# Pre-norm linear attention followed by a top-1 mixture-of-experts layer

A Trainium2 kernel in raw Bass, and a series of changes to it. Each change is traced through the code, then its result is given.

The attention half runs as a software pipeline over batches `b`: the Tensor engine does transposes and projections, the Scalar engine exponentials and PSUM copies, the Vector engine feature maps, scaling, residuals and routing, and the GpSimd engine the layer-norm scales. Each token's normalised row, residual row, probability and row number are scattered by expert into `rows_dram`. The Vector engine turns the expert counts into `tile_expert` and `tile_start`, one entry for each of `SLOT_TILES` tiles of 128 rows. Each tile is then loaded into `slot`, transposed, multiplied by its expert's weights through `w1_st`, `hid` and `w2_sb`, and scattered to `out` by row number. Every hand-over between engines, and most within one, is ordered by a counted semaphore.

## The inputs

The reference program's inputs, by name, type and shape:

~~~text
L0_attn_x: float32 [4, 512, 128]
L0_attn_wq: float32 [128, 128]
L0_attn_bq: float32 [128]
L0_attn_wk: float32 [128, 128]
L0_attn_bk: float32 [128]
L0_attn_wv: float32 [128, 128]
L0_attn_bv: float32 [128]
L0_attn_wo: float32 [128, 128]
L0_attn_bo: float32 [128]
L0_ffn_Wr: float32 [128, 8]
L0_ffn_W1: float32 [8, 128, 512]
L0_ffn_b1: float32 [8, 512]
L0_ffn_W2: float32 [8, 512, 128]
L0_ffn_b2: float32 [8, 128]
~~~

## The kernel

This version passes the check below.

~~~python
from contextlib import ExitStack
import concourse.bass as bass
from concourse import mybir
F32 = mybir.dt.float32
F16 = mybir.dt.float16
BF16 = mybir.dt.bfloat16
I32 = mybir.dt.int32
U32 = mybir.dt.uint32
ALU = mybir.AluOpType
ACT = mybir.ActivationFunctionType
AX_X = mybir.AxisListType.X
P = 128
HEADS = 16
LN_EPS = 1e-5
DEN_EPS = 1e-6
WARM_START = 14
WARM_ROUTING = 42
WARM_FIRST = 4
WARM_LAST = (3, 6, 10, 1, 3, 5)
VEC = 2
def preln_linear_attention_moe(nc, x, wq, bq, wk, bk, wv, bv, wo, bo, Wr, W1, b1, W2, b2, out):
    B, N, D = x.shape
    E, _, F = W1.shape
    assert D == P and N % P == 0 and F % P == 0
    J = N // P
    T = B * J
    TOK = B * N
    HD = D // HEADS
    FC = F // P
    SLOT_TILES = T + E - 1
    RING = 4
    W1_RING = 6
    SHIFT = 7
    PROB, NUMBER = D, D + 1
    TAIL = D + 4
    ROW = D + TAIL
    REGION = TOK + P
    NV = D + 1
    ND = D + HEADS
    CNT = J * E
    SKIP = 2 * TOK
    assert P == 1 << SHIFT
    with ExitStack() as ctx:
        def sb(name, shape, dt=F32):
            return ctx.enter_context(nc.sbuf_tensor(name, shape, dt))
        def ps(name, shape, dt=F32):
            return ctx.enter_context(nc.psum_tensor(name, shape, dt))
        def sem(name):
            return ctx.enter_context(nc.semaphore(name))
        rows_dram = nc.dram_tensor("routed_rows", [(E + 1) * REGION, ROW], F32, kind="Internal").ap()
        x_sb = sb("x_sb", [P, T, D])
        wq_sb = sb("wq_sb", [P, D])
        wkv_sb = sb("wkv_sb", [P, 2 * D])
        wo_sb = sb("wo_sb", [P, D])
        wr_sb = sb("wr_sb", [P, E])
        w2_sb = [sb(f"w2_sb{c}", [P, E, D]) for c in range(FC)]
        b1_rows = sb("b1_rows", [E * FC, P])
        b1_sb = sb("b1_sb", [P, E * FC])
        b2_sb = sb("b2_sb", [P, E * D])
        bias_in = sb("bias_in", [P, 4 * D])
        bias_b = sb("bias_b", [P, 4 * D])
        bias_hi = sb("bias_hi", [P, 4 * D], BF16)
        bias_rest = sb("bias_rest", [P, 4 * D])
        bias_mid = sb("bias_mid", [P, 4 * D], BF16)
        part_mask = sb("part_mask", [P, 1])
        part_step = sb("part_step", [P, 2])
        bias_rows = sb("bias_rows", [P, 4 * D], BF16)
        ident = sb("ident", [P, P])
        head_mask = sb("head_mask", [P, D])
        head_sel = sb("head_sel", [P, HEADS])
        before = sb("before", [P, P], F16)
        ones16 = sb("ones16", [P, P], F16)
        ones_bf = sb("ones_bf", [P, N], BF16)
        region = sb("region", [P, J, E])
        tile_row0 = sb("tile_row0", [P, SLOT_TILES])
        tile_no = sb("tile_no", [P, SLOT_TILES, E - 1])
        ones_e = sb("ones_e", [P, E])
        pad_rows = sb("pad_rows", [P, ROW])
        minus_half = sb("minus_half", [P, J])
        st1 = sb("st1", [P, T, 6])
        mv1 = sb("mv1", [P, T, 2])
        ve1 = sb("ve1", [P, T])
        nm1 = sb("nm1", [P, T])
        rs1 = sb("rs1", [P, T])
        nmr1 = sb("nmr1", [P, T])
        xn = sb("xn", [P, T, D])
        xnT = sb("xnT", [P, T, D])
        e_q = sb("e_q", [P, 2, N])
        qT = sb("qT", [P, B, N])
        e_k = sb("e_k", [P, 2 * J, D])
        k_sb = sb("k_sb", [P, T, D])
        v_sb = sb("v_sb", [P, T, NV])
        kvd = sb("kvd", [P, B, ND])
        den = sb("den", [P, T, HEADS])
        zed = sb("zed", [P, T, HEADS])
        sc = sb("sc", [P, T, D])
        scT = sb("scT", [P, T, D])
        st2 = sb("st2", [P, T, 6])
        mv2 = sb("mv2", [P, T, 2])
        ve2 = sb("ve2", [P, T])
        nm2 = sb("nm2", [P, T])
        rs2 = sb("rs2", [P, T])
        rows = sb("rows", [P, T, ROW])
        hT = sb("hT", [P, T, D])
        lmax = sb("lmax", [P, T])
        lm = sb("lm", [P, T, E])
        pick = sb("pick", [P, T, E])
        first = sb("first", [P, T])
        onehot = sb("onehot", [P, T, E], F16)
        total = sb("total", [P, B, E], F16)
        ex = sb("ex", [P, T, E])
        exsum = sb("exsum", [P, T])
        rk_m = sb("rk_m", [P, T, E])
        rank = sb("rank", [P, T])
        slot_at = sb("slot_at", [P, T], I32)
        count_up = sb("count_up", [P, E], I32)
        tiles_e = sb("tiles_e", [P, E], I32)
        tiles_incl = sb("tiles_incl", [P, E])
        past = sb("past", [P, SLOT_TILES, E - 1])
        tile_expert = sb("tile_expert", [P, SLOT_TILES + 1], I32)
        step_e = sb("step_e", [P, 2, E - 1])
        stepped = sb("stepped", [P, 2, SLOT_TILES, E - 1])
        stepped_n = sb("stepped_n", [P, 2, SLOT_TILES])
        start_own = sb("start_own", [P, SLOT_TILES])
        last_first = sb("last_first", [P, 1])
        tile_start = sb("tile_start", [P, SLOT_TILES + 1], I32)
        again = sb("again", [P, SLOT_TILES])
        skip_row = sb("skip_row", [P, SLOT_TILES], I32)
        part_no = sb("part_no", [P, 1])
        slot = sb("slot", [P, SLOT_TILES, ROW])
        tT = sb("tT", [P, RING, P])
        w1_st = sb("w1_st", [P, W1_RING, F])
        hid = sb("hid", [P, 2, FC, P])
        yb = sb("yb", [P, 2, D])
        pair23 = ps("bank23", [P, 2, 512])
        pair56 = ps("bank56", [P, 2, 512])
        bank = {i: ps(f"bank{i}", [P, 512]) for i in (0, 1, 4, 7)}
        bank |= {2: pair23[:, 0], 3: pair23[:, 1], 5: pair56[:, 0], 6: pair56[:, 1]}
        xnT_ps = bank[0]
        att_ps = bank[1]
        q_ps = bank[1]
        kv_ps = pair23[:].rearrange("p a (j c) -> p (a j) c", j=2)
        ks_ps = bank[4]
        hT_ps = bank[4]
        nd_ps = pair56[:].rearrange("p a (j c) -> p (a j) c", j=2)
        scT_ps = bank[7]
        lg_ps = bank[7][:, 0:J * E]
        rk_ps = bank[0][:, 0:J * E]
        b1_ps = bank[5]
        cnt_ps = bank[0]
        warm_ps = bank[2]
        tT_ps = [bank[0], bank[4]]
        hid_ps = [bank[2], bank[3]]
        y_ps = [bank[5], bank[6]]
        x_in = [sem(f"x_in{b}") for b in range(B)]
        wq_in, wkv_in, bias_in_s, wo_in, wr_in = sem("wq_in"), sem("wkv_in"), sem("bias_in_s"), sem("wo_in"), sem("wr_in")
        b1_in, b2_in, w2_in = sem("b1_in"), sem("b2_in"), sem("w2_in")
        w1_in = [sem(f"w1_in{k}") for k in range(W1_RING)]
        pool_set, pool_const = sem("pool_set"), sem("pool_const")
        masks_s, xnv_s, dve_const, bias_ch, bias_done = sem("masks_s"), sem("xnv_s"), sem("dve_const"), sem("bias_ch"), sem("bias_done")
        st1_s, mv1_s, ve1_s, rs1_s, nmr1_s, xn_s = sem("st1_s"), sem("mv1_s"), sem("ve1_s"), sem("rs1_s"), sem("nmr1_s"), sem("xn_s")
        xnT_mm, xnT_s = sem("xnT_mm"), sem("xnT_s")
        q_mm, eq_s, q_s = sem("q_mm"), sem("eq_s"), sem("q_s")
        kv_mm, ek_s, k_s, v_s = sem("kv_mm"), sem("ek_s"), sem("k_s"), sem("v_s")
        ks_mm, kvd_s = sem("ks_mm"), sem("kvd_s")
        nd_mm, den_s, zed_s, sc_s = sem("nd_mm"), sem("den_s"), sem("zed_s"), sem("sc_s")
        scT_mm, scT_s = sem("scT_mm"), sem("scT_s")
        att_mm, x1_s = sem("att_mm"), sem("x1_s")
        st2_s, mv2_s, ve2_s, rs2_s, h_s = sem("st2_s"), sem("mv2_s"), sem("ve2_s"), sem("rs2_s"), sem("h_s")
        hT_mm, hT_s = sem("hT_mm"), sem("hT_s")
        lg_mm, lmax_s, lm_s, pick_s, first_s, onehot_s, total_s = (sem("lg_mm"), sem("lmax_s"), sem("lm_s"), sem("pick_s"),
                                                                  sem("first_s"), sem("onehot_s"), sem("total_s"))
        ex_s, exsum_s, prob_s = sem("ex_s"), sem("exsum_s"), sem("prob_s")
        rk_mm, rkm_s, rank_s, slot_at_s, number_s = sem("rk_mm"), sem("rkm_s"), sem("rank_s"), sem("slot_at_s"), sem("number_s")
        rows_out, pads_out = sem("rows_out"), sem("pads_out")
        cnt_mm, route_ch, tile_expert_s, tile_start_s = (sem("cnt_mm"), sem("route_ch"), sem("tile_expert_s"),
                                                         sem("tile_start_s"))
        b1_mm, b1_s = sem("b1_mm"), sem("b1_s")
        slot_in = [sem(f"slot_in{i}") for i in range(SLOT_TILES)]
        y_out = sem("y_out")
        tT_mm, tT_s = sem("tT_mm"), sem("tT_s")
        hid_mm, hid_s, y_mm, yb_s, y_s = sem("hid_mm"), sem("hid_s"), sem("y_mm"), sem("yb_s"), sem("y_s")
        block = ctx.enter_context(nc.Block())
        x_v = x.rearrange("b (p j) d -> b p j d", j=J)
        out_flat = out.rearrange("b n d -> (b n) d")
        def tiles(b):
            return slice(b * J, (b + 1) * J)
        def tile_values(engine, table, top):
            return nc.values_load_multi_w_load_instructions(
                table[0:1, 0:SLOT_TILES], engines=[engine], min_val=0, max_val=top,
                skip_runtime_bounds_check_because="sums of counts of tokens and tiles, which the shapes bound")[1]
        @block.sync
        def _(sp):
            sp.dma_start(x_sb[:, tiles(0), :], x_v[0]).then_inc(x_in[0], 16)
            sp.dma_start(x_sb[:, tiles(1), :], x_v[1]).then_inc(x_in[1], 16)
            for i, bias in enumerate((bq, bk, bv, bo)):
                sp.dma_start(bias_in[:, i * D:(i + 1) * D], bias.partition_broadcast(P)).then_inc(bias_in_s, 16)
            for b in range(2, B):
                sp.dma_start(x_sb[:, tiles(b), :], x_v[b]).then_inc(x_in[b], 16)
            sp.dma_start(wo_sb[:], wo).then_inc(wo_in, 16)
            sp.dma_start(wr_sb[:], Wr).then_inc(wr_in, 16)
            sp.dma_start(b1_rows[:], b1.rearrange("e (c p) -> (e c) p", p=P)).then_inc(b1_in, 16)
            for c in range(FC):
                sp.dma_start(w2_sb[c][:], W2[:, c * P:(c + 1) * P, :].rearrange("e p d -> p e d")).then_inc(w2_in, 16)
            sp.dma_start(b2_sb[:], b2.rearrange("e d -> (e d)").partition_broadcast(P)).then_inc(b2_in, 16)
            sp.wait_ge(number_s, 2)
            sp.dma_start(rows_dram.rearrange("(r n) c -> r n c", n=REGION)[0:E, REGION - P:, :].rearrange("r p c -> p r c"),
                         pad_rows[:].unsqueeze(1).broadcast_to([P, E, ROW])).then_inc(pads_out, 16)
            w1_rows = W1.rearrange("e d f -> (e d) f")
            def stage_w1(i):
                if i >= W1_RING:
                    sp.wait_ge(hid_mm, i - W1_RING + 1)
                sp.dma_start(w1_st[:, i % W1_RING, :], w1_rows[bass.ds(expert[i] * D, D), :])\
                    .then_inc(w1_in[i % W1_RING], 16)
            sp.wait_ge(tile_expert_s, 1)
            expert = tile_values(mybir.EngineType.SP, tile_expert, E - 1)
            stage_w1(0)
            stage_w1(1)
            sp.wait_ge(tile_start_s, 1)
            at = tile_values(mybir.EngineType.SP, tile_start, (E + 1) * REGION - P)
            sp.wait_ge(pads_out, 16)
            sp.wait_ge(rows_out, 16 * T)
            for i in range(SLOT_TILES):
                sp.dma_start(slot[:, i, :], rows_dram[bass.ds(at[i], P), :]).then_inc(slot_in[i], 16)
                if i + 2 < SLOT_TILES:
                    stage_w1(i + 2)
            sp.wait_ge(y_out, 16 * SLOT_TILES)
        @block.gpsimd
        def _(pool):
            n = [0]
            def cleared(ins):
                n[0] += 1
                ins.then_inc(pool_set, 1)
                pool.wait_ge(pool_set, n[0])
            def select(t, pattern, cm, op, fill, base=0):
                return pool.affine_select(out=t, in_=t, compare_op=op, fill=fill, base=base, pattern=pattern,
                                          channel_multiplier=cm)
            cleared(pool.memset(ident[:], 0.0))
            select(ident[:], [[-1, P]], 1, ALU.not_equal, 1.0).then_inc(pool_const, 1)
            pool.memset(minus_half[:], -0.5).then_inc(pool_const, 1)
            cleared(pool.memset(part_mask[:], 1.0))
            select(part_mask[:], [[0, 1]], -1, ALU.is_ge, 0.0, base=2).then_inc(masks_s, 1)
            cleared(pool.memset(part_step[:], -1.0))
            select(part_step[:], [[-1, 2]], 1, ALU.is_ge, 0.0, base=-1).then_inc(masks_s, 1)
            def ln_scale(b, mv_s, mv, ve_s, ve, nm, rs_s, rs):
                pool.wait_ge(mv_s, J * (b + 1))
                pool.tensor_scalar(ve[:, tiles(b)], mv[:, tiles(b), 1], LN_EPS, None, ALU.add).then_inc(ve_s, 1)
                pool.tensor_scalar(nm[:, tiles(b)], mv[:, tiles(b), 0], -1.0, None, ALU.mult).then_inc(ve_s, 1)
                pool.wait_ge(ve_s, 2 * (b + 1))
                pool.tensor_tensor(rs[:, tiles(b)], ve[:, tiles(b)], minus_half[:], ALU.pow).then_inc(rs_s, 1)
                pool.wait_ge(rs_s, b + 1)
            def ln1(b):
                ln_scale(b, mv1_s, mv1, ve1_s, ve1, nm1, rs1_s, rs1)
                pool.tensor_tensor(nmr1[:, tiles(b)], nm1[:, tiles(b)], rs1[:, tiles(b)], ALU.mult).then_inc(nmr1_s, 1)
            def ln2(b):
                if b == B - 1:
                    pool.wait_ge(ve2_s, 2 * (b + 1))
                    pool.tensor_tensor(rs2[:, tiles(b)], ve2[:, tiles(b)], minus_half[:], ALU.pow).then_inc(rs2_s, 1)
                    return
                ln_scale(b, mv2_s, mv2, ve2_s, ve2, nm2, rs2_s, rs2)
                for t in range(b * J, (b + 1) * J):
                    pool.tensor_scalar(rows[:, t, 0:D], rows[:, t, D:2 * D], nm2[:, t:t + 1], rs2[:, t:t + 1],
                                       ALU.add, ALU.mult).then_inc(h_s, 1)
            def scatter_rows(b):
                pool.wait_ge(slot_at_s, b + 1)
                pool.wait_ge(prob_s, b + 1)
                pool.wait_ge(h_s, J * (b + 1))
                for t in range(b * J, (b + 1) * J):
                    pool.indirect_dma_start(
                        out=rows_dram, out_offset=bass.IndirectOffsetOnAxis(ap=slot_at[:, t:t + 1].bitcast(U32), axis=0),
                        in_=rows[:, t, :], in_offset=None, bounds_check=(E + 1) * REGION - 1, oob_is_err=False)\
                        .then_inc(rows_out, 16)
            def scatter_output(i):
                pool.wait_ge(y_s, i + 1)
                pool.indirect_dma_start(
                    out=out_flat,
                    out_offset=bass.IndirectOffsetOnAxis(ap=slot[:, i, D + NUMBER:D + NUMBER + 1].bitcast(U32), axis=0),
                    in_=slot[:, i, D:2 * D], in_offset=None, bounds_check=TOK - 1, oob_is_err=False)\
                    .then_inc(y_out, 16)
            ln1(0)
            cleared(pool.memset(head_mask[:], 1.0))
            hm = head_mask[:].rearrange("p (h e) -> p h e", e=HD)
            cleared(select(hm, [[-HD, HEADS], [0, HD]], 1, ALU.is_ge, 0.0))
            cleared(select(hm, [[HD, HEADS], [0, HD]], -1, ALU.is_ge, 0.0, base=HD - 1))
            cleared(pool.memset(head_sel[:], 1.0))
            cleared(select(head_sel[:], [[-HD, HEADS]], 1, ALU.is_ge, 0.0))
            select(head_sel[:], [[HD, HEADS]], -1, ALU.is_ge, 0.0, base=HD - 1).then_inc(pool_const, 1)
            ln1(1)
            cleared(pool.memset(before[:], 1.0))
            select(before[:], [[1, P]], -1, ALU.is_gt, 0.0).then_inc(pool_const, 1)
            pool.iota(region[:], pattern=[[0, J], [-1, E]], base=E, channel_multiplier=0,
                      allow_small_or_imprecise_dtypes=True).then_inc(pool_const, 1)
            ln1(2)
            ln1(3)
            pool.wait_ge(dve_const, 6)
            pool.iota(rows[:, :, D + NUMBER].bitcast(I32), pattern=[[N, B], [1, J]], base=0, channel_multiplier=J)\
                .then_inc(number_s, 1)
            pool.iota(pad_rows[:, D + NUMBER:D + NUMBER + 1].bitcast(I32), pattern=[[0, 1]], base=SKIP,
                      channel_multiplier=0).then_inc(number_s, 1)
            pool.iota(tile_row0[:], pattern=[[P, SLOT_TILES]], base=E * REGION, channel_multiplier=0,
                      allow_small_or_imprecise_dtypes=True).then_inc(pool_const, 1)
            pool.iota(part_no[:], pattern=[[0, 1]], base=0, channel_multiplier=1,
                      allow_small_or_imprecise_dtypes=True).then_inc(pool_const, 1)
            pool.iota(tile_no[:], pattern=[[1, SLOT_TILES], [0, E - 1]], base=0, channel_multiplier=0,
                      allow_small_or_imprecise_dtypes=True).then_inc(pool_const, 1)
            pool.wait_ge(number_s, 1)
            ln2(0)
            ln2(1)
            scatter_rows(0)
            ln2(2)
            scatter_rows(1)
            ln2(3)
            scatter_rows(2)
            scatter_rows(3)
            for i in range(SLOT_TILES):
                scatter_output(i)
        @block.scalar
        def _(act):
            act.dma_start(wq_sb[:], wq).then_inc(wq_in, 16)
            act.dma_start(wkv_sb[:, 0:D], wk).then_inc(wkv_in, 16)
            act.dma_start(wkv_sb[:, D:2 * D], wv).then_inc(wkv_in, 16)
            act.preload_act_table(ACT.Exp)
            def normalise(b):
                act.wait_ge(x_in[b], 16)
                act.wait_ge(nmr1_s, b + 1)
                for t in range(b * J, (b + 1) * J - (VEC if b == 0 else 0)):
                    act.activation(xn[:, t, :], x_sb[:, t, :], ACT.Identity, bias=nmr1[:, t:t + 1],
                                   scale=rs1[:, t:t + 1]).then_inc(xn_s, 1)
            def copy_xnT(b):
                act.wait_ge(xnT_mm, b + 1)
                act.copy(xnT[:, tiles(b), :], xnT_ps[:].rearrange("p (j d) -> p j d", j=J)).then_inc(xnT_s, 1)
            def exp_q(b):
                act.wait_ge(q_mm, b + 1)
                act.activation(e_q[:, b % 2, :], q_ps[:], ACT.Exp, bias=-1.0).then_inc(eq_s, 1)
            def exp_k_copy_v(b):
                for h in range(2):
                    act.wait_ge(kv_mm, 2 * b + h + 1)
                    ts = slice(b * J + 2 * h, b * J + 2 * h + 2)
                    kv = kv_ps[:, 2 * h:2 * h + 2, :]
                    es = slice(b % 2 * J + 2 * h, b % 2 * J + 2 * h + 2)
                    act.activation(e_k[:, es, :], kv[:, :, 0:D], ACT.Exp, bias=-1.0).then_inc(ek_s, 1)
                    act.copy(v_sb[:, ts, 0:D], kv[:, :, D:2 * D]).then_inc(v_s, 1)
            def copy_scT(b):
                act.wait_ge(scT_mm, b + 1)
                act.copy(scT[:, tiles(b), :], scT_ps[:].rearrange("p (j d) -> p j d", j=J)).then_inc(scT_s, 1)
            def copy_hT(b):
                act.wait_ge(hT_mm, b + 1)
                act.copy(hT[:, tiles(b), :], hT_ps[:].rearrange("p (j d) -> p j d", j=J)).then_inc(hT_s, 1)
            def exp_logits(b):
                act.wait_ge(lm_s, b + 1)
                act.activation(ex[:, tiles(b), :], lm[:, tiles(b), :], ACT.Exp).then_inc(ex_s, 1)
            normalise(0)
            for s in range(B + 2):
                if s < B:
                    copy_xnT(s)
                    if s + 1 < B:
                        normalise(s + 1)
                if 3 <= s <= B:
                    exp_logits(s - 3)
                if s < B:
                    exp_q(s)
                    exp_k_copy_v(s)
                if 1 <= s <= B:
                    copy_scT(s - 1)
                if s >= 2:
                    copy_hT(s - 2)
                if s == B:
                    exp_logits(s - 2)
            exp_logits(B - 1)
            act.wait_ge(b1_mm, 1)
            act.copy(b1_sb[:], b1_ps[:, 0:E * FC]).then_inc(b1_s, 1)
            act.preload_act_table(ACT.Gelu)
            act.wait_ge(tile_expert_s, 1)
            expert = tile_values(mybir.EngineType.Activation, tile_expert, E - 1)
            def copy_tT(i):
                act.wait_ge(tT_mm, i + 1)
                act.copy(tT[:, i % RING, :], tT_ps[i % 2][:, 0:P]).then_inc(tT_s, 1)
            def gelu(i):
                act.wait_ge(hid_mm, i + 1)
                for c in range(FC):
                    act.activation(hid[:, i % 2, c, :], hid_ps[i % 2][:, c * P:(c + 1) * P], ACT.Gelu,
                                   bias=b1_sb[:, bass.ds(expert[i] * FC + c, 1)]).then_inc(hid_s, 1)
            copy_tT(0)
            copy_tT(1)
            gelu(0)
            for i in range(SLOT_TILES):
                if i + 2 < SLOT_TILES:
                    copy_tT(i + 2)
                if i + 1 < SLOT_TILES:
                    gelu(i + 1)
        @block.vector
        def _(dve):
            dve.memset(ones_bf[:], 1.0).then_inc(dve_const, 1)
            dve.memset(ones16[:], 1.0).then_inc(dve_const, 1)
            dve.memset(ones_e[:], 1.0).then_inc(dve_const, 1)
            dve.memset(v_sb[:, :, D:NV], 1.0).then_inc(dve_const, 1)
            dve.memset(rows[:, :, 2 * D:ROW], 0.0).then_inc(dve_const, 1)
            dve.memset(pad_rows[:], 0.0).then_inc(dve_const, 1)
            def moments(t0, src, st_s, st, mv_s, mv):
                for t in range(t0, t0 + J):
                    dve.bn_stats(st[:, t, :], src[:, t, :]).then_inc(st_s, 1)
                for t in range(t0, t0 + J):
                    dve.wait_ge(st_s, t + 1)
                    dve.bn_aggr(mv[:, t, :], st[:, t, :]).then_inc(mv_s, 1)
            def moments1(b):
                dve.wait_ge(x_in[b], 16)
                moments(b * J, x_sb, st1_s, st1, mv1_s, mv1)
            def bias_parts():
                c = [0]
                def step(ins):
                    c[0] += 1
                    ins.then_inc(bias_ch, 1)
                    dve.wait_ge(bias_ch, c[0])
                dve.wait_ge(bias_in_s, 64)
                dve.wait_ge(masks_s, 2)
                dve.tensor_scalar(bias_b[:, 2 * D:], bias_in[:, 2 * D:], part_mask[:], None, ALU.mult)\
                    .then_inc(bias_ch, 1)
                c[0] += 1
                step(dve.tensor_scalar(bias_b[:, 0:2 * D], bias_in[:, 0:2 * D], 1.0, part_mask[:], ALU.add, ALU.mult))
                step(dve.tensor_copy(bias_hi[:], bias_b[:]))
                step(dve.scalar_tensor_tensor(out=bias_rest[:], in0=bias_hi[:], scalar=part_step[:, 0:1],
                                              in1=bias_b[:], op0=ALU.mult, op1=ALU.add))
                step(dve.tensor_copy(bias_mid[:], bias_rest[:]))
                dve.scalar_tensor_tensor(out=bias_rows[:], in0=bias_mid[:], scalar=part_step[:, 1:2],
                                         in1=bias_rest[:], op0=ALU.mult, op1=ALU.add).then_inc(bias_done, 1)
            def feature_q(b):
                dve.wait_ge(eq_s, b + 1)
                dve.scalar_tensor_tensor(out=qT[:, b, :], in0=e_q[:, b % 2, :], scalar=1.0, in1=q_ps[:], op0=ALU.min,
                                         op1=ALU.max).then_inc(q_s, 1)
            def feature_k(b):
                for h in range(2):
                    ts = slice(b * J + 2 * h, b * J + 2 * h + 2)
                    es = slice(b % 2 * J + 2 * h, b % 2 * J + 2 * h + 2)
                    kv = kv_ps[:, 2 * h:2 * h + 2, :]
                    dve.wait_ge(v_s, 2 * b + h + 1)
                    dve.scalar_tensor_tensor(out=k_sb[:, ts, :], in0=e_k[:, es, :], scalar=1.0, in1=kv[:, :, 0:D],
                                             op0=ALU.min, op1=ALU.max).then_inc(k_s, 1)
            def head_blocks(b):
                dve.wait_ge(ks_mm, b + 1)
                if b == 0:
                    dve.wait_ge(pool_const, 3)
                dve.tensor_tensor(kvd[:, b, 0:D], ks_ps[:, 0:D], head_mask[:], ALU.mult).then_inc(kvd_s, 1)
                dve.tensor_scalar(kvd[:, b, D:ND], head_sel[:], ks_ps[:, D:NV], None, ALU.mult).then_inc(kvd_s, 1)
            def attend(b):
                dve.wait_ge(nd_mm, b + 1)
                dve.tensor_scalar(den[:, tiles(b), :], nd_ps[:, :, D:ND], DEN_EPS, None, ALU.add).then_inc(den_s, 1)
                dve.wait_ge(den_s, b + 1)
                dve.reciprocal(zed[:, tiles(b), :], den[:, tiles(b), :]).then_inc(zed_s, 1)
                dve.wait_ge(zed_s, b + 1)
                dve.tensor_tensor(sc[:, tiles(b), :].rearrange("p j (h e) -> p j h e", e=HD),
                                  nd_ps[:, :, 0:D].rearrange("p j (h e) -> p j h e", e=HD),
                                  zed[:, tiles(b), :].unsqueeze(3).broadcast_to([P, J, HEADS, HD]), ALU.mult)\
                    .then_inc(sc_s, 1)
            def residual(b):
                dve.wait_ge(att_mm, b + 1)
                dve.tensor_tensor(rows[:, tiles(b), D:2 * D], att_ps[:].rearrange("p (j d) -> p j d", j=J),
                                  x_sb[:, tiles(b), :], ALU.add).then_inc(x1_s, 1)
                dve.wait_ge(x1_s, b + 1)
                moments(b * J, rows[:, :, D:2 * D], st2_s, st2, mv2_s, mv2)
            def last_scales(b):
                dve.wait_ge(mv2_s, J * (b + 1))
                dve.tensor_scalar(ve2[:, tiles(b)], mv2[:, tiles(b), 1], LN_EPS, None, ALU.add).then_inc(ve2_s, 1)
                dve.tensor_scalar(nm2[:, tiles(b)], mv2[:, tiles(b), 0], -1.0, None, ALU.mult).then_inc(ve2_s, 1)
            def last_rows(b):
                dve.wait_ge(ve2_s, 2 * (b + 1))
                dve.wait_ge(rs2_s, b + 1)
                for t in range(b * J, (b + 1) * J):
                    dve.tensor_scalar(rows[:, t, 0:D], rows[:, t, D:2 * D], nm2[:, t:t + 1], rs2[:, t:t + 1],
                                      ALU.add, ALU.mult).then_inc(h_s, 1)
            def route(b):
                ts = tiles(b)
                lg = lg_ps.rearrange("p (j e) -> p j e", j=J)
                dve.wait_ge(lg_mm, b + 1)
                dve.tensor_reduce(lmax[:, ts], lg, AX_X, ALU.max).then_inc(lmax_s, 1)
                dve.wait_ge(lmax_s, b + 1)
                dve.tensor_tensor(lm[:, ts, :], lg, lmax[:, ts].unsqueeze(2).broadcast_to([P, J, E]), ALU.subtract)\
                    .then_inc(lm_s, 1)
                dve.wait_ge(lm_s, b + 1)
                if b == 0:
                    dve.wait_ge(pool_const, 5)
                dve.scalar_tensor_tensor(out=pick[:, ts, :], in0=lm[:, ts, :], scalar=0.0, in1=region[:],
                                         op0=ALU.is_equal, op1=ALU.mult).then_inc(pick_s, 1)
                dve.wait_ge(pick_s, b + 1)
                dve.tensor_reduce(first[:, ts], pick[:, ts, :], AX_X, ALU.max).then_inc(first_s, 1)
                dve.wait_ge(first_s, b + 1)
                dve.tensor_tensor(onehot[:, ts, :], region[:], first[:, ts].unsqueeze(2).broadcast_to([P, J, E]),
                                  ALU.is_equal).then_inc(onehot_s, 1)
                dve.wait_ge(onehot_s, b + 1)
                with nc.allow_low_precision(reason="counts up to the tiles of a batch"):
                    dve.tensor_reduce(total[:, b, :], onehot[:, ts, :].rearrange("p j e -> p e j"), AX_X, ALU.add)\
                        .then_inc(total_s, 1)
            def top_probability(b):
                dve.wait_ge(ex_s, b + 1)
                dve.tensor_reduce(exsum[:, tiles(b)], ex[:, tiles(b), :], AX_X, ALU.add).then_inc(exsum_s, 1)
                dve.wait_ge(exsum_s, b + 1)
                dve.reciprocal(rows[:, tiles(b), 2 * D], exsum[:, tiles(b)]).then_inc(prob_s, 1)
            def slots(b):
                ts = tiles(b)
                if b < B - 1:
                    dve.wait_ge(rk_mm, b + 1)
                dve.tensor_tensor(rk_m[:, ts, :], rk_ps.rearrange("p (j e) -> p j e", j=J),
                                  onehot[:, ts, :], ALU.mult).then_inc(rkm_s, 1)
                dve.wait_ge(rkm_s, b + 1)
                dve.tensor_reduce(rank[:, ts], rk_m[:, ts, :], AX_X, ALU.add).then_inc(rank_s, 1)
                dve.wait_ge(rank_s, b + 1)
                dve.scalar_tensor_tensor(out=slot_at[:, ts], in0=first[:, ts], scalar=float(REGION), in1=rank[:, ts],
                                         op0=ALU.mult, op1=ALU.add).then_inc(slot_at_s, 1)
            moments1(0)
            moments1(1)
            dve.wait_ge(nmr1_s, 1)
            for t in range(J - VEC, J):
                dve.tensor_scalar(xn[:, t, :], x_sb[:, t, :], rs1[:, t:t + 1], nmr1[:, t:t + 1], ALU.mult, ALU.add)\
                    .then_inc(xnv_s, 1)
            bias_parts()
            for b in range(2, B):
                moments1(b)
            for s in range(B + 2):
                if 1 <= s <= B:
                    head_blocks(s - 1)
                if 3 <= s <= B:
                    route(s - 3)
                if s < B:
                    feature_q(s)
                if 1 <= s <= B:
                    attend(s - 1)
                if s < B:
                    feature_k(s)
                if 3 <= s <= B:
                    top_probability(s - 3)
                    slots(s - 3)
                if 1 <= s <= B:
                    residual(s - 1)
                if s == B:
                    last_scales(B - 1)
                if s >= B:
                    route(s - 2)
                if s == B:
                    last_rows(B - 1)
                    top_probability(B - 2)
                    slots(B - 2)
            top_probability(B - 1)
            c = [0]
            def step(ins):
                c[0] += 1
                ins.then_inc(route_ch, 1)
                dve.wait_ge(route_ch, c[0])
            dve.wait_ge(pool_const, 8)
            dve.wait_ge(cnt_mm, 1)
            cnt = cnt_ps[:, CNT:CNT + E]
            slots(B - 1)
            step(dve.tensor_scalar(count_up[:], cnt, float(P - 1), None, ALU.add))
            step(dve.tensor_scalar(tiles_e[:], count_up[:], SHIFT, None, ALU.logical_shift_right))
            dve.scalar_tensor_tensor(out=step_e[:, 1, :], in0=cnt[:, 1:E], scalar=float(P - 1 - REGION),
                                     in1=count_up[:, 0:E - 1], op0=ALU.add, op1=ALU.subtract).then_inc(route_ch, 1)
            c[0] += 1
            step(dve.tensor_tensor_scan(tiles_incl[:], ones_e[:], tiles_e[:], 0.0, ALU.mult, ALU.add))
            step(dve.tensor_tensor(past[:], tile_no[:],
                                   tiles_incl[:, 0:E - 1].unsqueeze(1).broadcast_to([P, SLOT_TILES, E - 1]), ALU.is_ge))
            with nc.allow_low_precision(reason="whole numbers up to the number of experts"):
                dve.tensor_reduce(tile_expert[:, 0:SLOT_TILES], past[:], AX_X, ALU.add).then_inc(tile_expert_s, 1)
            dve.tensor_scalar(last_first[:], count_up[:, 0:1], float(E * REGION - P - (P - 1)), None, ALU.add)\
                .then_inc(route_ch, 1)
            c[0] += 1
            step(dve.tensor_scalar(step_e[:, 0, :], tiles_e[:, 0:E - 1], float(-P), float(-REGION), ALU.mult, ALU.add))
            step(dve.tensor_tensor(stepped[:], past[:].unsqueeze(1).broadcast_to([P, 2, SLOT_TILES, E - 1]),
                                   step_e[:].unsqueeze(2).broadcast_to([P, 2, SLOT_TILES, E - 1]), ALU.mult))
            step(dve.tensor_reduce(stepped_n[:], stepped[:], AX_X, ALU.add))
            step(dve.tensor_tensor(start_own[:], stepped_n[:, 0, :], tile_row0[:], ALU.add))
            dve.scalar_tensor_tensor(out=tile_start[:, 0:SLOT_TILES], in0=stepped_n[:, 1, :], scalar=last_first[:],
                                     in1=start_own[:], op0=ALU.add, op1=ALU.min).then_inc(tile_start_s, 1)
            step(dve.scalar_tensor_tensor(out=again[:], in0=stepped_n[:, 1, :], scalar=last_first[:], in1=start_own[:],
                                          op0=ALU.add, op1=ALU.subtract))
            step(dve.tensor_scalar(again[:], again[:], part_no[:], 0.0, ALU.add, ALU.is_lt))
            step(dve.tensor_scalar(skip_row[:], again[:], float(SKIP), None, ALU.mult))
            dve.wait_ge(tile_expert_s, 1)
            expert = tile_values(mybir.EngineType.DVE, tile_expert, E - 1)
            def output_rows(i):
                dve.wait_ge(y_mm, i + 1)
                dve.tensor_tensor(yb[:, i % 2, :], y_ps[i % 2][:, 0:D], b2_sb[:, bass.ds(expert[i] * D, D)], ALU.add)\
                    .then_inc(yb_s, 1)
                at = slot[:, i, D + NUMBER:D + NUMBER + 1].bitcast(I32)
                dve.tensor_tensor(at, at, skip_row[:, i:i + 1], ALU.max)
                dve.wait_ge(yb_s, i + 1)
                dve.scalar_tensor_tensor(out=slot[:, i, D:2 * D], in0=yb[:, i % 2, :],
                                         scalar=slot[:, i, D + PROB:D + PROB + 1], in1=slot[:, i, D:2 * D],
                                         op0=ALU.mult, op1=ALU.add).then_inc(y_s, 1)
            dve.wait_ge(b2_in, 16)
            for i in range(SLOT_TILES):
                dve.wait_ge(slot_in[i], 16)
                output_rows(i)
        @block.tensor
        def _(pe):
            def normalised_T(b):
                if b == 0:
                    pe.wait_ge(pool_const, 1)
                else:
                    pe.wait_ge(xnT_s, b)
                for j in range(J):
                    if b:
                        pe.wait_ge(xn_s, b * J + j + 1 - VEC)
                    elif j < J - VEC:
                        pe.wait_ge(xn_s, j + 1)
                    else:
                        pe.wait_ge(xnv_s, j + 1 - (J - VEC))
                    last = pe.transpose(xnT_ps[:, j * P:(j + 1) * P], xn[:, b * J + j, :], ident[:])
                last.then_inc(xnT_mm, 1)
            def product_ks(b):
                pe.wait_ge(k_s, 2 * (b + 1))
                pe.wait_ge(v_s, 2 * (b + 1))
                if b == 0:
                    pe.wait_ge(dve_const, 6)
                if b >= 2:
                    pe.wait_ge(hT_s, b - 1)
                for j in range(J):
                    t = b * J + j
                    last = pe.matmul(ks_ps[:, 0:NV], k_sb[:, t, :], v_sb[:, t, :], start=j == 0, stop=j == J - 1)
                last.then_inc(ks_mm, 1)
            def product_q(b):
                pe.wait_ge(xnT_s, b + 1)
                if b == 0:
                    pe.wait_ge(wq_in, 16)
                elif b >= 2:
                    pe.wait_ge(x1_s, b - 1)
                else:
                    pe.wait_ge(q_s, b)
                pe.matmul(q_ps[:], wq_sb[:], xnT[:, tiles(b), :].rearrange("p j d -> p (j d)"), start=True, stop=False)
                if b == 0:
                    pe.wait_ge(bias_done, 1)
                pe.matmul(q_ps[:], bias_rows[:, 0:D], ones_bf[:], start=False, stop=True).then_inc(q_mm, 1)
            def product_kv(b):
                if b == 0:
                    pe.wait_ge(wkv_in, 32)
                else:
                    pe.wait_ge(k_s, 2 * b)
                    pe.wait_ge(v_s, 2 * b)
                for j in range(J):
                    dst = kv_ps[:, j, :]
                    pe.matmul(dst, xnT[:, b * J + j, :], wkv_sb[:], start=True, stop=False)
                    last = pe.matmul(dst, ones_bf[:, 0:P], bias_rows[:, D:3 * D], start=False, stop=True)
                    if j % 2:
                        last.then_inc(kv_mm, 1)
            def product_nd(b):
                pe.wait_ge(q_s, b + 1)
                pe.wait_ge(kvd_s, 2 * (b + 1))
                if b >= 1:
                    pe.wait_ge(sc_s, b)
                for j in range(J):
                    last = pe.matmul(nd_ps[:, j, 0:ND], qT[:, b, j * P:(j + 1) * P],
                                     kvd[:, b, :], start=True, stop=True)
                last.then_inc(nd_mm, 1)
            def scores_T(b):
                pe.wait_ge(sc_s, b + 1)
                if b >= 2:
                    pe.wait_ge(lm_s, b - 1)
                for j in range(J):
                    last = pe.transpose(scT_ps[:, j * P:(j + 1) * P], sc[:, b * J + j, :], ident[:])
                last.then_inc(scT_mm, 1)
            def rows_T(b):
                pe.wait_ge(kvd_s, 2 * min(b + 2, B))
                for j in range(J):
                    pe.wait_ge(h_s, b * J + j + 1)
                    last = pe.transpose(hT_ps[:, j * P:(j + 1) * P], rows[:, b * J + j, 0:D], ident[:])
                last.then_inc(hT_mm, 1)
            def product_o(b):
                pe.wait_ge(scT_s, b + 1)
                pe.wait_ge(q_s, min(b + 2, B))
                if b == 0:
                    pe.wait_ge(wo_in, 16)
                for j in range(J):
                    dst = att_ps[:, j * D:(j + 1) * D]
                    pe.matmul(dst, scT[:, b * J + j, :], wo_sb[:], start=True, stop=False)
                    last = pe.matmul(dst, ones_bf[:, 0:P], bias_rows[:, 3 * D:4 * D], start=False, stop=True)
                last.then_inc(att_mm, 1)
            def logits(b):
                pe.wait_ge(hT_s, b + 1)
                pe.wait_ge(scT_s, min(b + 2, B))
                if b == B - 1:
                    pe.wait_ge(lm_s, b)
                if b == 0:
                    pe.wait_ge(wr_in, 16)
                for j in range(J):
                    last = pe.matmul(lg_ps[:, j * E:(j + 1) * E], hT[:, b * J + j, :], wr_sb[:], start=True, stop=True)
                last.then_inc(lg_mm, 1)
            def rank_sums(b):
                if b == 0:
                    pe.wait_ge(pool_const, 4)
                pe.wait_ge(onehot_s, b + 1)
                pe.wait_ge(xnT_s, B)
                if b >= 1:
                    pe.wait_ge(rkm_s, b)
                pe.wait_ge(total_s, b + 1)
                t0 = b * J
                rk = rk_ps
                pe.matmul(rk, before[:], onehot[:, tiles(b), :].rearrange("p j e -> p (j e)"), start=True, stop=False)
                for a in range(b):
                    pe.matmul(rk.rearrange("p (j e) -> p j e", e=E), ones16[:],
                              total[:, a:a + 1, :].broadcast_to([P, J, E]), start=False, stop=False)
                for j in range(J - 1):
                    last = pe.matmul(rk[:, (j + 1) * E:].rearrange("p (j e) -> p j e", e=E), ones16[:],
                                     onehot[:, t0 + j:t0 + j + 1, :].broadcast_to([P, J - 1 - j, E]), start=False,
                                     stop=j == J - 2)
                if b < B - 1:
                    last.then_inc(rk_mm, 1)
                    return
                for a in range(B):
                    last = pe.matmul(cnt_ps[:, CNT:CNT + E], ones16[:], total[:, a, :], start=a == 0, stop=a == B - 1)
                last.then_inc(cnt_mm, 1)
            def keep_warm(n):
                for _ in range(n):
                    pe.matmul(warm_ps[:], ones_bf[:, 0:P], ones_bf[:], start=True, stop=True)
            pe.wait_ge(dve_const, 1)
            keep_warm(WARM_START)
            for s in range(B + 2):
                if s < B:
                    normalised_T(s)
                if s == 0:
                    keep_warm(WARM_FIRST)
                if 1 <= s <= B:
                    product_ks(s - 1)
                if s < B:
                    product_q(s)
                if s == B:
                    keep_warm(WARM_LAST[0])
                if 1 <= s <= B:
                    product_nd(s - 1)
                if s < B:
                    product_kv(s)
                if 3 <= s <= B:
                    rank_sums(s - 3)
                if s == B:
                    keep_warm(WARM_LAST[1])
                if 1 <= s <= B:
                    scores_T(s - 1)
                if s >= 2:
                    rows_T(s - 2)
                if 1 <= s <= B:
                    product_o(s - 1)
                if s == B + 1:
                    keep_warm(WARM_LAST[4])
                if s >= 2:
                    logits(s - 2)
                if s == B:
                    keep_warm(WARM_LAST[2])
                    rank_sums(B - 2)
                    keep_warm(WARM_LAST[3])
            pe.wait_ge(b1_in, 16)
            pe.wait_ge(sc_s, B)
            pe.transpose(b1_ps[:, 0:E * FC], b1_rows[:], ident[0:E * FC, 0:E * FC]).then_inc(b1_mm, 1)
            keep_warm(WARM_LAST[5])
            rank_sums(B - 1)
            keep_warm(WARM_ROUTING)
            pe.wait_ge(tile_expert_s, 1)
            expert = tile_values(mybir.EngineType.PE, tile_expert, E - 1)
            def slots_T(i):
                if i >= 2:
                    pe.wait_ge(tT_s, i - 1)
                pe.wait_ge(slot_in[i], 16)
                pe.transpose(tT_ps[i % 2][:, 0:P], slot[:, i, 0:D], ident[:]).then_inc(tT_mm, 1)
            def hidden(i):
                pe.wait_ge(tT_s, i + 1)
                pe.wait_ge(w1_in[i % W1_RING], 16 * (i // W1_RING + 1))
                if i >= 2:
                    pe.wait_ge(hid_s, (i - 1) * FC)
                for c in range(FC):
                    last = pe.matmul(hid_ps[i % 2][:, c * P:(c + 1) * P], w1_st[:, i % W1_RING, c * P:(c + 1) * P],
                                     tT[:, i % RING, :], start=True, stop=True)
                last.then_inc(hid_mm, 1)
            def down(i):
                if i == 0:
                    pe.wait_ge(w2_in, 16 * FC)
                pe.wait_ge(hid_s, (i + 1) * FC)
                if i >= 2:
                    pe.wait_ge(yb_s, i - 1)
                for c in range(FC):
                    last = pe.matmul(y_ps[i % 2][:, 0:D], hid[:, i % 2, c, :],
                                     w2_sb[c][:].rearrange("p e d -> p (e d)")[:, bass.ds(expert[i] * D, D)],
                                     start=c == 0, stop=c == FC - 1)
                last.then_inc(y_mm, 1)
            pe.wait_ge(b1_s, 1)
            slots_T(0)
            slots_T(1)
            hidden(0)
            for i in range(SLOT_TILES):
                if i + 2 < SLOT_TILES:
                    slots_T(i + 2)
                if i + 1 < SLOT_TILES:
                    hidden(i + 1)
                down(i)
_INS = ['L0_attn_x', 'L0_attn_wq', 'L0_attn_bq', 'L0_attn_wk', 'L0_attn_bk', 'L0_attn_wv', 'L0_attn_bv', 'L0_attn_wo',
        'L0_attn_bo', 'L0_ffn_Wr', 'L0_ffn_W1', 'L0_ffn_b1', 'L0_ffn_W2', 'L0_ffn_b2']
def kernel(**inputs):
    import numpy as _np
    import concourse.bacc as _bacc
    from concourse import mybir as _mybir
    from concourse.bass_utils import run_bass_kernel_spmd as _run
    nc = _bacc.Bacc("TRN2", target_bir_lowering=False, num_devices=1)
    arrays, args = {}, []
    for name in _INS:
        a = _np.ascontiguousarray(inputs[name])
        arrays[f"in_{name}_dram"] = a
        args.append(nc.dram_tensor(f"in_{name}_dram", a.shape, _mybir.dt.from_np(a.dtype), kind="ExternalInput").ap())
    shape = inputs['L0_attn_x'].shape
    args.append(nc.dram_tensor("out_0_dram", shape, _mybir.dt.float32, kind="ExternalOutput").ap())
    preln_linear_attention_moe(nc, *args)
    r = _run(nc, [arrays], core_ids=[0])
    return r.results[0]["out_0_dram"]
~~~

## The check

Each version is built for the chip and then run in the instruction-level simulator with its race detector on. The run must end, and the outputs must be finite and agree with the reference within bounds. A version can fail by a data race (a PSUM bank conflict among them), a semaphore race, a deadlock, NaN or inf, wrong values, a read of memory that it has not written, or a refusal by the build. The simulator fills memory that was never written with NaN and refuses most reads of bytes that still belong to an earlier tile.

## Change 1, to the kernel above

~~~diff
--- before.py
+++ after.py
@@ -53,6 +53,7 @@
         wkv_sb = sb("wkv_sb", [P, 2 * D])
         wo_sb = sb("wo_sb", [P, D])
         wr_sb = sb("wr_sb", [P, E])
+        w1_sb = sb("w1_sb", [P, E, F])
         w2_sb = [sb(f"w2_sb{c}", [P, E, D]) for c in range(FC)]
         b1_rows = sb("b1_rows", [E * FC, P])
         b1_sb = sb("b1_sb", [P, E * FC])
@@ -154,8 +155,7 @@
         y_ps = [bank[5], bank[6]]
         x_in = [sem(f"x_in{b}") for b in range(B)]
         wq_in, wkv_in, bias_in_s, wo_in, wr_in = sem("wq_in"), sem("wkv_in"), sem("bias_in_s"), sem("wo_in"), sem("wr_in")
-        b1_in, b2_in, w2_in = sem("b1_in"), sem("b2_in"), sem("w2_in")
-        w1_in = [sem(f"w1_in{k}") for k in range(W1_RING)]
+        b1_in, b2_in, w1_in, w2_in = sem("b1_in"), sem("b2_in"), sem("w1_in"), sem("w2_in")
         pool_set, pool_const = sem("pool_set"), sem("pool_const")
         masks_s, xnv_s, dve_const, bias_ch, bias_done = sem("masks_s"), sem("xnv_s"), sem("dve_const"), sem("bias_ch"), sem("bias_done")
         st1_s, mv1_s, ve1_s, rs1_s, nmr1_s, xn_s = sem("st1_s"), sem("mv1_s"), sem("ve1_s"), sem("rs1_s"), sem("nmr1_s"), sem("xn_s")
@@ -178,7 +178,7 @@
         b1_mm, b1_s = sem("b1_mm"), sem("b1_s")
         slot_in = [sem(f"slot_in{i}") for i in range(SLOT_TILES)]
         y_out = sem("y_out")
-        tT_mm, tT_s = sem("tT_mm"), sem("tT_s")
+        tT_mm, tT_s, w1_s = sem("tT_mm"), sem("tT_s"), sem("w1_s")
         hid_mm, hid_s, y_mm, yb_s, y_s = sem("hid_mm"), sem("hid_s"), sem("y_mm"), sem("yb_s"), sem("y_s")
         block = ctx.enter_context(nc.Block())
         x_v = x.rearrange("b (p j) d -> b p j d", j=J)
@@ -200,30 +200,21 @@
             sp.dma_start(wo_sb[:], wo).then_inc(wo_in, 16)
             sp.dma_start(wr_sb[:], Wr).then_inc(wr_in, 16)
             sp.dma_start(b1_rows[:], b1.rearrange("e (c p) -> (e c) p", p=P)).then_inc(b1_in, 16)
+            for h in range(2):
+                es = slice(h * E // 2, (h + 1) * E // 2)
+                sp.dma_start(w1_sb[:, es, :], W1[es].rearrange("e d f -> d e f")).then_inc(w1_in, 16)
             for c in range(FC):
                 sp.dma_start(w2_sb[c][:], W2[:, c * P:(c + 1) * P, :].rearrange("e p d -> p e d")).then_inc(w2_in, 16)
             sp.dma_start(b2_sb[:], b2.rearrange("e d -> (e d)").partition_broadcast(P)).then_inc(b2_in, 16)
             sp.wait_ge(number_s, 2)
             sp.dma_start(rows_dram.rearrange("(r n) c -> r n c", n=REGION)[0:E, REGION - P:, :].rearrange("r p c -> p r c"),
                          pad_rows[:].unsqueeze(1).broadcast_to([P, E, ROW])).then_inc(pads_out, 16)
-            w1_rows = W1.rearrange("e d f -> (e d) f")
-            def stage_w1(i):
-                if i >= W1_RING:
-                    sp.wait_ge(hid_mm, i - W1_RING + 1)
-                sp.dma_start(w1_st[:, i % W1_RING, :], w1_rows[bass.ds(expert[i] * D, D), :])\
-                    .then_inc(w1_in[i % W1_RING], 16)
-            sp.wait_ge(tile_expert_s, 1)
-            expert = tile_values(mybir.EngineType.SP, tile_expert, E - 1)
-            stage_w1(0)
-            stage_w1(1)
             sp.wait_ge(tile_start_s, 1)
             at = tile_values(mybir.EngineType.SP, tile_start, (E + 1) * REGION - P)
             sp.wait_ge(pads_out, 16)
             sp.wait_ge(rows_out, 16 * T)
             for i in range(SLOT_TILES):
                 sp.dma_start(slot[:, i, :], rows_dram[bass.ds(at[i], P), :]).then_inc(slot_in[i], 16)
-                if i + 2 < SLOT_TILES:
-                    stage_w1(i + 2)
             sp.wait_ge(y_out, 16 * SLOT_TILES)
         @block.gpsimd
         def _(pool):
@@ -571,9 +562,14 @@
             step(dve.scalar_tensor_tensor(out=again[:], in0=stepped_n[:, 1, :], scalar=last_first[:], in1=start_own[:],
                                           op0=ALU.add, op1=ALU.subtract))
             step(dve.tensor_scalar(again[:], again[:], part_no[:], 0.0, ALU.add, ALU.is_lt))
-            step(dve.tensor_scalar(skip_row[:], again[:], float(SKIP), None, ALU.mult))
+            dve.tensor_scalar(skip_row[:], again[:], float(SKIP), None, ALU.mult).then_inc(route_ch, 1)
             dve.wait_ge(tile_expert_s, 1)
             expert = tile_values(mybir.EngineType.DVE, tile_expert, E - 1)
+            def stage_w1(i):
+                if i >= W1_RING:
+                    dve.wait_ge(hid_mm, i - W1_RING + 1)
+                dve.tensor_copy(w1_st[:, i % W1_RING, :],
+                                w1_sb[:].rearrange("p e f -> p (e f)")[:, bass.ds(expert[i] * F, F)]).then_inc(w1_s, 1)
             def output_rows(i):
                 dve.wait_ge(y_mm, i + 1)
                 dve.tensor_tensor(yb[:, i % 2, :], y_ps[i % 2][:, 0:D], b2_sb[:, bass.ds(expert[i] * D, D)], ALU.add)\
@@ -584,8 +580,13 @@
                 dve.scalar_tensor_tensor(out=slot[:, i, D:2 * D], in0=yb[:, i % 2, :],
                                          scalar=slot[:, i, D + PROB:D + PROB + 1], in1=slot[:, i, D:2 * D],
                                          op0=ALU.mult, op1=ALU.add).then_inc(y_s, 1)
+            dve.wait_ge(w1_in, 32)
+            for i in range(W1_RING):
+                stage_w1(i)
             dve.wait_ge(b2_in, 16)
             for i in range(SLOT_TILES):
+                if i + W1_RING < SLOT_TILES:
+                    stage_w1(i + W1_RING)
                 dve.wait_ge(slot_in[i], 16)
                 output_rows(i)
         @block.tensor
@@ -758,7 +759,7 @@
                 pe.transpose(tT_ps[i % 2][:, 0:P], slot[:, i, 0:D], ident[:]).then_inc(tT_mm, 1)
             def hidden(i):
                 pe.wait_ge(tT_s, i + 1)
-                pe.wait_ge(w1_in[i % W1_RING], 16 * (i // W1_RING + 1))
+                pe.wait_ge(w1_s, i + 1)
                 if i >= 2:
                     pe.wait_ge(hid_s, (i - 1) * FC)
                 for c in range(FC):
~~~

The change loads all of W1 into a new buffer `w1_sb`, has the Vector engine copy each tile's expert weights into `w1_st` under `w1_s`, and drops the wait after the `skip_row` write. Two things are to be checked: whether the `skip_row` write is complete before `output_rows` reads it, and whether the `hid_mm` waits in `stage_w1` can always be met by the Tensor engine's order of `slots_T`, `hidden` and `down`.

The Vector engine both writes `skip_row` and reads it, in `dve.tensor_tensor(at, at, skip_row[:, i:i + 1], ALU.max)`. Between the write and the first read its queue now holds copies 0 to 6 of `stage_w1` and the `yb` addition. The Trainium skill's page "VectorE: DVE Perf Modes" states that a single intervening Vector op already removes a stale same-engine read. The first read also stands behind `dve.wait_ge(y_mm, i + 1)`, and `down(0)` follows `hidden(0)`, which waited on `w1_s` for copy 0, queued after the `skip_row` write. The value read is the finished one.

Copies 0 to 5 wait for no `hid_mm`. In pass k, copy k + 6 waits for `hid_mm` >= k + 1, with `output_rows(k - 1)` already issued. `hidden(k)` needs copy k, issued earlier, and follows `slots_T(k + 1)` and `down(k - 2)`. The slot loads wait for no copy, and `down(k - 2)` needs `yb_s` >= k - 3, from `output_rows(k - 4)`. Then `output_rows(k)` needs `down(k)`, behind `hidden(k + 1)`, whose copy is also issued. Every wait points at earlier work.

Verdict: it passes the check.

Result: the version passed the check.

## Change 2, on top of change 1

~~~diff
--- before.py
+++ after.py
@@ -29,7 +29,7 @@
     FC = F // P
     SLOT_TILES = T + E - 1
     RING = 4
-    W1_RING = 6
+    W1_RING = 3
     SHIFT = 7
     PROB, NUMBER = D, D + 1
     TAIL = D + 4
@@ -73,9 +73,9 @@
         ones16 = sb("ones16", [P, P], F16)
         ones_bf = sb("ones_bf", [P, N], BF16)
         region = sb("region", [P, J, E])
-        tile_row0 = sb("tile_row0", [P, SLOT_TILES])
-        tile_no = sb("tile_no", [P, SLOT_TILES, E - 1])
-        ones_e = sb("ones_e", [P, E])
+        tile_row0 = sb("tile_row0", [1, SLOT_TILES])
+        tile_no = sb("tile_no", [1, SLOT_TILES, E - 1])
+        ones_e = sb("ones_e", [1, E])
         pad_rows = sb("pad_rows", [P, ROW])
         minus_half = sb("minus_half", [P, J])
         st1 = sb("st1", [P, T, 6])
@@ -114,20 +114,17 @@
         rk_m = sb("rk_m", [P, T, E])
         rank = sb("rank", [P, T])
         slot_at = sb("slot_at", [P, T], I32)
-        count_up = sb("count_up", [P, E], I32)
-        tiles_e = sb("tiles_e", [P, E], I32)
-        tiles_incl = sb("tiles_incl", [P, E])
-        past = sb("past", [P, SLOT_TILES, E - 1])
-        tile_expert = sb("tile_expert", [P, SLOT_TILES + 1], I32)
-        step_e = sb("step_e", [P, 2, E - 1])
-        stepped = sb("stepped", [P, 2, SLOT_TILES, E - 1])
-        stepped_n = sb("stepped_n", [P, 2, SLOT_TILES])
-        start_own = sb("start_own", [P, SLOT_TILES])
-        last_first = sb("last_first", [P, 1])
-        tile_start = sb("tile_start", [P, SLOT_TILES + 1], I32)
-        again = sb("again", [P, SLOT_TILES])
-        skip_row = sb("skip_row", [P, SLOT_TILES], I32)
-        part_no = sb("part_no", [P, 1])
+        count_up = sb("count_up", [1, E], I32)
+        tiles_e = sb("tiles_e", [1, E], I32)
+        tiles_incl = sb("tiles_incl", [1, E])
+        past = sb("past", [1, SLOT_TILES, E - 1])
+        tile_expert = sb("tile_expert", [1, SLOT_TILES + 1], I32)
+        step_e = sb("step_e", [1, 2, E - 1])
+        stepped = sb("stepped", [1, 2, SLOT_TILES, E - 1])
+        stepped_n = sb("stepped_n", [1, 2, SLOT_TILES])
+        start_own = sb("start_own", [1, SLOT_TILES])
+        last_first = sb("last_first", [1, 1])
+        tile_start = sb("tile_start", [1, SLOT_TILES + 1], I32)
         slot = sb("slot", [P, SLOT_TILES, ROW])
         tT = sb("tT", [P, RING, P])
         w1_st = sb("w1_st", [P, W1_RING, F])
@@ -290,8 +287,6 @@
                       channel_multiplier=0).then_inc(number_s, 1)
             pool.iota(tile_row0[:], pattern=[[P, SLOT_TILES]], base=E * REGION, channel_multiplier=0,
                       allow_small_or_imprecise_dtypes=True).then_inc(pool_const, 1)
-            pool.iota(part_no[:], pattern=[[0, 1]], base=0, channel_multiplier=1,
-                      allow_small_or_imprecise_dtypes=True).then_inc(pool_const, 1)
             pool.iota(tile_no[:], pattern=[[1, SLOT_TILES], [0, E - 1]], base=0, channel_multiplier=0,
                       allow_small_or_imprecise_dtypes=True).then_inc(pool_const, 1)
             pool.wait_ge(number_s, 1)
@@ -535,9 +530,9 @@
                 c[0] += 1
                 ins.then_inc(route_ch, 1)
                 dve.wait_ge(route_ch, c[0])
-            dve.wait_ge(pool_const, 8)
+            dve.wait_ge(pool_const, 7)
             dve.wait_ge(cnt_mm, 1)
-            cnt = cnt_ps[:, CNT:CNT + E]
+            cnt = cnt_ps[0:1, CNT:CNT + E]
             slots(B - 1)
             step(dve.tensor_scalar(count_up[:], cnt, float(P - 1), None, ALU.add))
             step(dve.tensor_scalar(tiles_e[:], count_up[:], SHIFT, None, ALU.logical_shift_right))
@@ -546,23 +541,19 @@
             c[0] += 1
             step(dve.tensor_tensor_scan(tiles_incl[:], ones_e[:], tiles_e[:], 0.0, ALU.mult, ALU.add))
             step(dve.tensor_tensor(past[:], tile_no[:],
-                                   tiles_incl[:, 0:E - 1].unsqueeze(1).broadcast_to([P, SLOT_TILES, E - 1]), ALU.is_ge))
+                                   tiles_incl[:, 0:E - 1].unsqueeze(1).broadcast_to([1, SLOT_TILES, E - 1]), ALU.is_ge))
             with nc.allow_low_precision(reason="whole numbers up to the number of experts"):
                 dve.tensor_reduce(tile_expert[:, 0:SLOT_TILES], past[:], AX_X, ALU.add).then_inc(tile_expert_s, 1)
             dve.tensor_scalar(last_first[:], count_up[:, 0:1], float(E * REGION - P - (P - 1)), None, ALU.add)\
                 .then_inc(route_ch, 1)
             c[0] += 1
             step(dve.tensor_scalar(step_e[:, 0, :], tiles_e[:, 0:E - 1], float(-P), float(-REGION), ALU.mult, ALU.add))
-            step(dve.tensor_tensor(stepped[:], past[:].unsqueeze(1).broadcast_to([P, 2, SLOT_TILES, E - 1]),
-                                   step_e[:].unsqueeze(2).broadcast_to([P, 2, SLOT_TILES, E - 1]), ALU.mult))
+            step(dve.tensor_tensor(stepped[:], past[:].unsqueeze(1).broadcast_to([1, 2, SLOT_TILES, E - 1]),
+                                   step_e[:].unsqueeze(2).broadcast_to([1, 2, SLOT_TILES, E - 1]), ALU.mult))
             step(dve.tensor_reduce(stepped_n[:], stepped[:], AX_X, ALU.add))
             step(dve.tensor_tensor(start_own[:], stepped_n[:, 0, :], tile_row0[:], ALU.add))
             dve.scalar_tensor_tensor(out=tile_start[:, 0:SLOT_TILES], in0=stepped_n[:, 1, :], scalar=last_first[:],
                                      in1=start_own[:], op0=ALU.add, op1=ALU.min).then_inc(tile_start_s, 1)
-            step(dve.scalar_tensor_tensor(out=again[:], in0=stepped_n[:, 1, :], scalar=last_first[:], in1=start_own[:],
-                                          op0=ALU.add, op1=ALU.subtract))
-            step(dve.tensor_scalar(again[:], again[:], part_no[:], 0.0, ALU.add, ALU.is_lt))
-            dve.tensor_scalar(skip_row[:], again[:], float(SKIP), None, ALU.mult).then_inc(route_ch, 1)
             dve.wait_ge(tile_expert_s, 1)
             expert = tile_values(mybir.EngineType.DVE, tile_expert, E - 1)
             def stage_w1(i):
@@ -574,8 +565,6 @@
                 dve.wait_ge(y_mm, i + 1)
                 dve.tensor_tensor(yb[:, i % 2, :], y_ps[i % 2][:, 0:D], b2_sb[:, bass.ds(expert[i] * D, D)], ALU.add)\
                     .then_inc(yb_s, 1)
-                at = slot[:, i, D + NUMBER:D + NUMBER + 1].bitcast(I32)
-                dve.tensor_tensor(at, at, skip_row[:, i:i + 1], ALU.max)
                 dve.wait_ge(yb_s, i + 1)
                 dve.scalar_tensor_tensor(out=slot[:, i, D:2 * D], in0=yb[:, i % 2, :],
                                          scalar=slot[:, i, D + PROB:D + PROB + 1], in1=slot[:, i, D:2 * D],
~~~

The change keeps the routing tables on one partition, removes `part_no`, `again` and `skip_row` with the masking of row numbers, and sets `W1_RING` to 3. Two things are to be checked: whether every token's row of `out` is written safely by `scatter_output` when `tile_start` makes tiles overlap, and whether `wait_ge(pool_const, 7)` covers every constant that the routing steps read.

An expert with c rows has tiles at multiples of 128 in its region, and `op1=ALU.min` in the `tile_start` write pulls its last tile back to row c - 128. For c = 300 the starts are 0, 128 and 172, so rows 172 to 255 sit in two tiles. With `skip_row` gone, both copies of such a row keep a token number below `TOK`, and `bounds_check=TOK - 1` lets both through.

`scatter_output(i)` waits only on `pool.wait_ge(y_s, i + 1)`. The sole wait on `y_out` is the sync queue's last line, so neighbouring scatters can be in flight together and write the same rows of `out`. The Trainium skill's page "DMA: Bandwidth & Descriptors" states that nothing orders DMAs across engines except a waited completion semaphore. This is a race of two writes. Both carry the same value, so a chip would end with the same bytes; the ordering rule alone is broken.

At the second place, `pool_const` receives seven increments: `ident`, `minus_half`, `head_sel`, `before`, `region`, `tile_row0`, `tile_no`. A value of 7 needs all of them, so that wait is right.

Verdict: it fails with a data race.

Result: the version failed with a data race.

~~~text
RaceCondition: Single-core race (core 0)
WRITE(out_0_dram) without proper synchronization with prior op WRITE(out_0_dram) that updates y_out to 32, but this WRITE only waited on y_out >= 0. Both are SDMA packets (numbered per (queue, engine) ring, over the whole run, in the order their producers registered them): prior is packet #17 on SWDGE queue 0 (qPoolDynamic) engine 11; current is packet #18 on SWDGE queue 0 (qPoolDynamic) engine 0: different SDMA engines of one queue, and nothing but a waited semaphore orders packets across engines. Remedy: wait the earlier DMA's semaphore before issuing the later one, or keep every packet of o [cut]
[cut]
~~~

## Change 3, on top of change 1

~~~diff
--- before.py
+++ after.py
@@ -562,7 +562,7 @@
             step(dve.scalar_tensor_tensor(out=again[:], in0=stepped_n[:, 1, :], scalar=last_first[:], in1=start_own[:],
                                           op0=ALU.add, op1=ALU.subtract))
             step(dve.tensor_scalar(again[:], again[:], part_no[:], 0.0, ALU.add, ALU.is_lt))
-            dve.tensor_scalar(skip_row[:], again[:], float(SKIP), None, ALU.mult).then_inc(route_ch, 1)
+            step(dve.tensor_scalar(skip_row[:], again[:], float(SKIP), None, ALU.mult))
             dve.wait_ge(tile_expert_s, 1)
             expert = tile_values(mybir.EngineType.DVE, tile_expert, E - 1)
             def stage_w1(i):
~~~

The change issues the `skip_row` write through `step`, so the Vector engine waits on `route_ch` before it loads the expert numbers. Two things are to be checked: whether `c[0]` equals the number of increments that `route_ch` has received once this write completes, and whether `skip_row` is complete before `output_rows` reads it.

`route_ch` is incremented only by the Vector engine's routing chain. `count_up` and `tiles_e` give 1 and 2. The write of `step_e[:, 1, :]` gives 3, with its own `c[0] += 1`. `tiles_incl` and `past` give 4 and 5, and `last_first` gives 6, again with `c[0] += 1`. `step_e[:, 0, :]`, `stepped`, `stepped_n` and `start_own` give 7 to 10, and the two writes of `again` give 11 and 12. The `tile_expert` and `tile_start` writes increment other semaphores and leave `c[0]` alone. The `skip_row` write therefore makes both numbers 13, and `dve.wait_ge(route_ch, c[0])` can be met.

The semaphore has exactly 13 increments up to this point, one per instruction, so it reaches 13 only when the `skip_row` write itself has completed. The wait stands on the Vector queue before `tile_values`, before every `stage_w1` copy and before `output_rows(0)`. The read `dve.tensor_tensor(at, at, skip_row[:, i:i + 1], ALU.max)` is on that same queue, so it starts with `skip_row` whole.

Verdict: it passes the check.

Result: the version passed the check.
